# GCN layer reassociated as (A_norm·h)·Wᵀ: per-group projection stage removed, projection done in the output tail, staging buffers and semaphores reassigned

A Trainium2 kernel in raw Bass, reviewed for correctness before it was run.

## The reference

~~~python
import numpy as np
import jax
import jax.numpy as jnp
def _softmax(x, axis=-1):
    return jax.nn.softmax(x, axis=axis)
def _gelu(x):
    return jax.nn.gelu(x, approximate=True)
def _silu(x):
    return jax.nn.silu(x)
def _sigmoid(x):
    return jax.nn.sigmoid(x)
def _layernorm(x, axis=-1, eps=1e-05):
    m = jnp.mean(x, axis=axis, keepdims=True)
    v = jnp.var(x, axis=axis, keepdims=True)
    return (x - m) / jnp.sqrt(v + eps)
def _scatter_add(tgt, idx, src, axis=0):
    return tgt.at[idx].add(src)
def _segment_sum(src, seg, n):
    return jax.ops.segment_sum(src, seg, n)
kernel_name = 'mk_adj_preln_d1_adj_r2_a7ce50'
def setup_inputs(seed: int=0):
    np.random.seed(seed)
    _w = jnp.asarray
    def _rec_inputs():
        import jax
        import jax.numpy as jnp
        _gk = jax.random.key(seed)
        x = -0.0005207 + 1.001 * jax.random.normal(jax.random.fold_in(_gk, 1), (8192, 128), jnp.float32)
        _w = (1.0 + jnp.arange(8192, dtype=jnp.float32)) ** (-0.5)
        _w = _w / _w.mean()
        _pij = jnp.clip(0.000488281 * _w[:, None] * _w[None, :], 0.0, 1.0)
        _a = jax.random.uniform(jax.random.fold_in(_gk, 2), (8192, 8192)) < _pij
        _a = jnp.logical_or(_a, jnp.eye(8192, dtype=bool))
        _af = _a.astype(jnp.float32)
        _af = _af * jax.random.uniform(jax.random.fold_in(_gk, 3), (8192, 8192), jnp.float32, 0.05, 1)
        adj = _af
        return (x, adj)
    x, adj = _rec_inputs()
    def _L0_gnn_setup():
        import jax, jax.numpy as jnp
        import numpy as np
        N = 4096
        D_IN = 128
        D_OUT = 128
        key = jax.random.key(seed)
        k1, k2, k3 = jax.random.split(key, 3)
        x = jax.random.normal(k1, (N, D_IN), dtype=jnp.float32)
        adj = jax.random.uniform(k2, (N, N), dtype=jnp.float32)
        W = jax.random.normal(k3, (D_OUT, D_IN), dtype=jnp.float32) * (1.0 / np.sqrt(D_IN))
        return {'x': x, 'adj': adj, 'W': W}
    _L0_gnn_all = _L0_gnn_setup()
    _L0_gnn_in = {k: v for k, v in _L0_gnn_all.items() if k in ('W',)}
    del _L0_gnn_all
    return {'x': x, 'adj': adj, 'L0_gnn_W': _L0_gnn_in['W']}
def reference(x, adj, L0_gnn_W):
    import jax
    import jax.numpy as jnp
    def _L0_gnn_ref(x, adj, W):
        import jax, jax.numpy as jnp
        import numpy as np
        N = 4096
        D_IN = 128
        D_OUT = 128
        A_hat = adj + jnp.eye(adj.shape[0], dtype=adj.dtype)
        d_inv_sqrt = jnp.sum(A_hat, axis=1) ** (-0.5)
        A_norm = d_inv_sqrt[:, None] * A_hat * d_inv_sqrt[None, :]
        support = x @ W.T
        out = A_norm @ support
        return jax.nn.relu(out)
    h = jnp.maximum(_layernorm(x, axis=-1), 0.0)
    x = x + _L0_gnn_ref(h, adj, L0_gnn_W)
    return x
_drawn_inputs = setup_inputs
def setup_inputs(seed=0):
    import zlib
    import numpy as np
    out = dict(_drawn_inputs(seed))
    spreads = {}
    factors = {}
    for name, (base, spread) in spreads.items():
        noise = np.random.default_rng([zlib.crc32(name.encode()), seed]).standard_normal(out[name].shape)
        drawn = base * np.exp(spread * noise) if base else spread * noise
        out[name] = jnp.asarray(drawn.astype(out[name].dtype))
    for name, factor in factors.items():
        out[name] = (out[name] * factor).astype(out[name].dtype)
    return out
~~~

## The kernel before

This version passed the check below.

~~~python
import concourse.bass as bass
from concourse import mybir
from contextlib import ExitStack
F32 = mybir.dt.float32
ALU = mybir.AluOpType
ACT = mybir.ActivationFunctionType
AXX = mybir.AxisListType.X
P = 128
Q = 32
NQ = P // Q
SUB = 4
B = P * SUB
M = B // Q
BAND = 3
WIDER = 3
LEAD = 1
FIRST = 2
SLOTS = 17
PAIR = 2
NAT = 3
FETCH_LAG = 9
DEGREE_LAG = 0.75
PARK_LAG = 1.5
GATHER_APART = 2
NACC = BAND + 3
def last_held(i, groups):
    return min(i + BAND + (i % WIDER == 0), groups - 1)
class Plan:
    def __init__(self, groups):
        self.groups = groups
        self.loads, self.units, events = [], [], []
        at, where, arrived = 0.0, {}, []
        def event(pos, *what):
            events.append((pos, len(events), what))
        def load(i, j, summed, used):
            arrived.append(len(self.loads) + 1.0)
            self.loads.append((i, j, summed, used))
            return len(self.loads) - 1
        def products(blocks, start, span):
            nonlocal at
            n = len(blocks) * SUB
            for q in range(n):
                i, j = blocks[q // SUB]
                m = where[i, j]
                summed = self.loads[m][2]
                at = max(at, start + span * q / n, arrived[m])
                event(at, "unit", len(self.units))
                self.units.append((m, i, j, q % SUB))
                if q % SUB == SUB - 1:
                    if summed and j == last_held(i, groups):
                        if j < groups - 1:
                            event(at + PARK_LAG, "park", i)
                        else:
                            done.append((at + PARK_LAG, i))
        done = []
        lead = []
        for g in range(groups):
            held = [(i, g - 1) for i in range(g) if g - 1 <= last_held(i, groups)]
            off = held[1:][-LEAD:]
            held = lead + held[:len(held) - len(off)]
            lead = off
            left = [(g, j) for j in range(g)]
            far = [(g, j) for j in range(last_held(g, groups) + 1, groups)]
            near = [(g, j) for j in range(last_held(g, groups), g - 1, -1)]
            key = {b: (len(held) + m - 1) / (len(held) + len(left)) for m, b in enumerate(left)}
            key |= {b: (m + 0.5) / len(far) for m, b in enumerate(far)}
            for b in sorted(key, key=key.get) + near:
                where[b] = load(*b, True, b not in far)
                for s in range(SUB):
                    event(arrived[-1] + s / SUB, "sum", where[b], s)
            start = g * groups + 1.0
            for k, what in enumerate(("normalise", "hidden", "turn", "turned", "project", "raw")):
                event(start + 3 + k, what, g)
            products(held + left, start + 0.1, groups - 0.2)
            event((g + 1) * groups + 1.0, "fold", g)
            event((g + 1) * groups + 1.0 + DEGREE_LAG, "scale", g)
        g = groups
        products(lead, g * groups + 1.1, len(lead))
        again = [i for i in range(groups) if last_held(i, groups) < groups - 1]
        for i in again[:1] + again[:0:-1]:
            blocks = [(i, j) for j in range(last_held(i, groups) + 1, groups)]
            for b in blocks:
                where[b] = load(*b, False, True)
            if i == 0:
                products(blocks[:FIRST], at, FIRST)
                last = [(k, g - 1) for k in range(g) if k not in again]
                products(last, at, len(last))
                blocks = blocks[FIRST:]
            products(blocks, at, len(blocks))
            done.append((at + PARK_LAG, i))
        pos = 0
        for ready, i in sorted(done):
            pos = max(pos + GATHER_APART, ready)
            event(pos, "gather", i)
            event(pos + 1, "turn out", i)
            event(pos + 1.75, "finish", i)
            event(pos + 4, "store", i)
        self.timeline = [what for _, _, what in sorted(events)]
        last_use, first = {}, {}
        for pos, e in enumerate(self.timeline):
            m = e[1] if e[0] == "sum" else self.units[e[1]][0] if e[0] == "unit" else None
            if m is not None:
                last_use[m] = pos
        holds = [None] * SLOTS
        self.slots, self.evicted = [], []
        for n in range(len(self.loads)):
            s = min(range(SLOTS), key=lambda s: (-1, s) if holds[s] is None else (last_use[holds[s]], s))
            self.slots.append(s)
            self.evicted.append(holds[s])
            holds[s] = n
        after = {}
        for n, m in enumerate(self.evicted):
            at = -1 if m is None else min(last_use[m] + FETCH_LAG, len(self.timeline) - 1)
            after.setdefault(max([at] + [k for k in after]), []).append(n)
        merged = [("fetch", n) for n in after.get(-1, [])]
        for pos, e in enumerate(self.timeline):
            merged += [e] + [("fetch", n) for n in after.get(pos, [])]
        self.timeline = merged
def sums_on_act(far, i, n, s):
    if far:
        return True
    share = min(0.8 + 3 * max(i - 2, 0) / 16, 2.5)
    return s >= SUB - (int(share * (n + 1)) - int(share * n))
def gcn_kernel(nc, x, adj, w, out):
    N, D = x.shape
    G = N // B
    EPS = 1e-5
    plan = Plan(G)
    units, timeline = plan.units, plan.timeline
    x_v = x.rearrange("(g q t c) d -> g q c t d", q=NQ, t=SUB, c=Q)
    out_v = out.rearrange("(g q t c) d -> g q c t d", q=NQ, t=SUB, c=Q)
    block_v = adj.rearrange("(i m r) (j q c) -> i j q r m c", m=M, r=Q, q=NQ, c=P)
    far_v = adj.rearrange("(i q t r) (j c) -> i j q r t c", q=NQ, t=SUB, r=Q, c=B)
    assert Q * SUB == P and plan.groups * B == N
    ctx = ExitStack()
    with ctx:
        def sb(name, shape, dt=F32):
            return ctx.enter_context(nc.sbuf_tensor(name, shape, dt))
        def pb(name):
            return ctx.enter_context(nc.psum_tensor(name, [P, B], F32))
        def sem(name):
            return ctx.enter_context(nc.semaphore(name))
        A = [sb(f"A{r}", [P, M * P]) for r in range(SLOTS)]
        AT = [sb(f"AT{r}", [P, PAIR, B]) for r in range(NAT)]
        S = sb("S", [P, G, SUB, D])
        parked = sb("parked", [P, max(e[1] for e in timeline if e[0] == "park") + 1, B])
        near_sums = sb("near_sums", [P, 2, G, M])
        far_sums = sb("far_sums", [P, 2, SUB, G])
        near_sum = sb("near_sum", [P, M])
        far_sum = sb("far_sum", [P, SUB])
        same_row = sb("same_row", [P, Q])
        degree = sb("degree", [P, G, SUB])
        factor = sb("factor", [P, G, SUB])
        minus_half = sb("minus_half", [P, SUB])
        ident = sb("ident", [P, P])
        w_rows = sb("w_rows", [P, D])
        wT = sb("wT", [P, P])
        xg = sb("xg", [P, SUB, D])
        h = sb("h", [P, SUB, D])
        hT = sb("hT", [P, B])
        raw = sb("raw", [P, SUB, D])
        spare = sb("spare", [P, SUB, D])
        stats = sb("stats", [P, SUB, 6])
        moments = sb("moments", [P, SUB, 2])
        variance = sb("variance", [P, SUB])
        minus_mean = sb("minus_mean", [P, SUB])
        rstd = sb("rstd", [P, SUB])
        shift = sb("shift", [P, SUB])
        junk = sb("junk", [P, 2, B], mybir.dt.bfloat16)
        total, fin, x_out = hT, (spare, h), (xg, raw)
        acc = [pb(f"acc{r}") for r in range(NACC)]
        aux = pb("aux")
        fold = pb("fold")
        block_in = [sem(f"block_in{r}") for r in range(SLOTS)]
        w_in = sem("w_in")
        x_in = sem("x_in")
        x_out_in = [sem(f"x_out_in{r}") for r in range(2)]
        stored = [sem(f"stored{r}") for r in range(2)]
        ident_ready = sem("ident_ready")
        consts_ready = sem("consts_ready")
        wT_made = sem("wT_made")
        wT_ready = sem("wT_ready")
        eye_added = sem("eye_added")
        pair_ready = sem("pair_ready")
        multiplied = sem("multiplied")
        act_summed = sem("act_summed")
        dve_summed = sem("dve_summed")
        parked_ready = sem("parked_ready")
        stats_ready = sem("stats_ready")
        moments_ready = sem("moments_ready")
        var_ready = sem("var_ready")
        rstd_ready = sem("rstd_ready")
        shift_ready = sem("shift_ready")
        h_ready = sem("h_ready")
        h_turned = sem("h_turned")
        hT_ready = sem("hT_ready")
        projected = sem("projected")
        raw_ready = sem("raw_ready")
        same_row_ready = sem("same_row_ready")
        near_sum_ready = sem("near_sum_ready")
        folded = sem("folded")
        degree_ready = sem("degree_ready")
        factor_ready = sem("factor_ready")
        s_ready = sem("s_ready")
        total_ready = sem("total_ready")
        out_turned = sem("out_turned")
        relu_ready = sem("relu_ready")
        fin_ready = sem("fin_ready")
        group_of = [i for i, _, _, _ in plan.loads]
        def far(n):
            return not plan.loads[n][3]
        def on_act(n, s):
            return sums_on_act(far(n), group_of[n], n, s)
        act_sum_no, dve_sum_no = {}, {}
        for e in timeline:
            if e[0] == "sum":
                to = act_sum_no if on_act(*e[1:]) else dve_sum_no
                to[e[1:]] = len(to) + 1
        act_sums_by, dve_sums_by, diagonal_by = {}, {}, {}
        for (n, s), k in act_sum_no.items():
            act_sums_by[n] = k
        for (n, s), k in dve_sum_no.items():
            dve_sums_by[n] = k
        last_unit = {}
        for k, (n, i, j, t) in enumerate(units):
            last_unit[n] = k
        uses = []
        for n in range(len(plan.loads)):
            m = plan.evicted[n]
            uses.append(1 if m is None else uses[m] + 1)
        parks = [e[1] for e in timeline if e[0] == "park"]
        gathers = [e[1] for e in timeline if e[0] == "gather"]
        parks_of = set(parks)
        bank = {}
        starts = {}
        row_end = {}
        emptied_by = {}
        free = [(b, None) for b in range(NACC)]
        for e in timeline:
            if e[0] == "unit":
                k = e[1]
                row = units[k][1], plan.loads[units[k][0]][2]
                if row not in bank:
                    starts[row] = k
                    bank[row], emptied_by[row] = free.pop(0)
                row_end[row] = k
            elif e[0] in ("park", "gather"):
                free.append((bank[e[1], e[0] == "park" or e[1] not in parks_of], e))
        def block_there(eng, n):
            eng.wait_ge(block_in[plan.slots[n]], 16 * NQ * uses[n])
        def block_free(eng, n):
            m = plan.evicted[n]
            if m is None:
                return
            if m in act_sums_by:
                eng.wait_ge(act_summed, act_sums_by[m])
            if m in dve_sums_by:
                eng.wait_ge(dve_summed, dve_sums_by[m])
            if m in last_unit:
                eng.wait_ge(pair_ready, last_unit[m] // PAIR + 1)
        def load_quadrants(eng, n, quadrants):
            i, j = plan.loads[n][:2]
            for q in quadrants:
                to = A[plan.slots[n]][Q * q:Q * (q + 1), :]
                if far(n):
                    to, of = to.rearrange("r (t c) -> r t c", t=SUB), far_v[i, j, q]
                else:
                    to, of = to.rearrange("r (m c) -> r m c", m=M), block_v[i, j, q]
                eng.dma_start(to, of).then_inc(block_in[plan.slots[n]], 16)
        def by_node(rows):
            return rows.rearrange("f (q t c) -> f q t c", q=NQ, t=SUB)
        def nodes_in(eng, to, g, signal):
            for q in range(NQ):
                eng.dma_start(to[Q * q:Q * (q + 1)], x_v[g, q]).then_inc(signal, 16)
        block = ctx.enter_context(nc.Block())
        @block.sync
        def _(sp):
            sp.dma_start(w_rows[:], w[:, :]).then_inc(w_in, 16)
            nodes_in(sp, xg, 0, x_in)
            for n, (i, j, summed, used) in enumerate(plan.loads):
                if summed and n % G == G // 2 and n // G + 1 < G:
                    g = n // G + 1
                    sp.wait_ge(h_ready, g)
                    nodes_in(sp, xg, g, x_in)
                block_free(sp, n)
                load_quadrants(sp, n, (0, 1))
        @block.gpsimd
        def _(pool):
            nc.gpsimd.memset(ident[:], 0.0).then_inc(consts_ready, 1)
            pool.wait_ge(consts_ready, 1)
            nc.gpsimd.affine_select(out=ident[:], in_=ident[:], compare_op=ALU.not_equal, fill=1.0, base=0,
                                    pattern=[[-1, P]], channel_multiplier=1).then_inc(ident_ready, 1)
            nc.gpsimd.memset(minus_half[:], -0.5).then_inc(consts_ready, 1)
            pool.wait_ge(ident_ready, 1)
            pool.wait_ge(consts_ready, 2)
            eyes, fins = 0, 0
            for e in timeline:
                if e[0] == "sum" and plan.loads[e[1]][0] == plan.loads[e[1]][1]:
                    n, t = e[1:]
                    block_there(pool, n)
                    tile = A[plan.slots[n]][:].rearrange("p (q t c) -> p q t c", q=NQ, t=SUB)[
                        :, :, t, Q * t:Q * (t + 1)]
                    nc.gpsimd.tensor_tensor(out=tile, in0=tile, in1=ident[:].rearrange("p (q c) -> p q c", q=NQ),
                                            op=ALU.add).then_inc(eye_added, 1)
                elif e[0] == "normalise":
                    g = e[1]
                    pool.wait_ge(var_ready, g + 1)
                    if g >= 1:
                        pool.wait_ge(h_ready, g)
                    nc.gpsimd.tensor_tensor(out=rstd[:], in0=variance[:], in1=minus_half[:],
                                            op=ALU.pow).then_inc(rstd_ready, 1)
                    pool.wait_ge(rstd_ready, g + 1)
                    nc.gpsimd.tensor_tensor(out=shift[:], in0=minus_mean[:], in1=rstd[:],
                                            op=ALU.mult).then_inc(shift_ready, 1)
                elif e[0] == "scale":
                    g = e[1]
                    pool.wait_ge(degree_ready, g + 1)
                    nc.gpsimd.tensor_tensor(out=factor[:, g, :], in0=degree[:, g, :], in1=minus_half[:],
                                            op=ALU.pow).then_inc(factor_ready, 1)
                    pool.wait_ge(factor_ready, g + 1)
                    pool.wait_ge(raw_ready, g + 1)
                    nc.gpsimd.tensor_tensor(out=S[:, g], in0=raw[:],
                                            in1=factor[:, g, :].unsqueeze(2).broadcast_to([P, SUB, D]),
                                            op=ALU.mult).then_inc(s_ready, 1)
                elif e[0] == "finish":
                    pool.wait_ge(relu_ready, fins + 1)
                    pool.wait_ge(x_out_in[fins % 2], 16 * NQ * (fins // 2 + 1))
                    nc.gpsimd.tensor_tensor(out=fin[fins % 2][:], in0=fin[fins % 2][:], in1=x_out[fins % 2][:],
                                            op=ALU.add).then_inc(fin_ready, 1)
                    fins += 1
        @block.scalar
        def _(act):
            act.wait_ge(wT_made, 1)
            nc.scalar.copy(wT[:], aux[:, 0:P]).then_inc(wT_ready, 1)
            turned_out = fins = stores = 0
            for e in timeline:
                if e[0] == "fetch":
                    block_free(act, e[1])
                    load_quadrants(act, e[1], (2, 3))
                elif e[0] == "sum" and on_act(*e[1:]):
                    n, s = e[1:]
                    i, j = plan.loads[n][:2]
                    block_there(act, n)
                    if i == j:
                        act.wait_ge(eye_added, SUB * (i + 1))
                    if i >= 2:
                        act.wait_ge(degree_ready, i - 1)
                    no = act_sum_no[n, s]
                    if no > 2:
                        act.wait_ge(act_summed, no - 2)
                    if far(n):
                        nc.scalar.activation(junk[:, no % 2, :], A[plan.slots[n]][:, s * B:(s + 1) * B], ACT.Copy,
                                             accum_out=far_sums[:, i % 2, s, j:j + 1]).then_inc(act_summed, 1)
                    else:
                        for m in range(SUB * s, SUB * (s + 1)):
                            last = nc.scalar.activation(
                                junk[:, no % 2, m % SUB * P:(m % SUB + 1) * P],
                                A[plan.slots[n]][:, m * P:(m + 1) * P], ACT.Copy,
                                accum_out=near_sums[:, i % 2, j, m:m + 1])
                        last.then_inc(act_summed, 1)
                elif e[0] == "park":
                    i = e[1]
                    act.wait_ge(multiplied, row_end[i, True] + 1)
                    nc.scalar.copy(parked[:, i, :], acc[bank[i, True]][:]).then_inc(parked_ready, 1)
                elif e[0] == "hidden":
                    g = e[1]
                    act.wait_ge(shift_ready, g + 1)
                    for s in range(SUB):
                        last = nc.scalar.activation(h[:, s, :], xg[:, s, :], ACT.Relu, bias=shift[:, s:s + 1],
                                                    scale=rstd[:, s:s + 1])
                    last.then_inc(h_ready, 1)
                elif e[0] == "turned":
                    g = e[1]
                    act.wait_ge(h_turned, g + 1)
                    nc.scalar.copy(hT[:], aux[:]).then_inc(hT_ready, 1)
                elif e[0] == "raw":
                    g = e[1]
                    act.wait_ge(projected, g + 1)
                    if g >= 1:
                        act.wait_ge(s_ready, g)
                    nc.scalar.copy(raw[:], aux[:]).then_inc(raw_ready, 1)
                elif e[0] == "turn out":
                    if turned_out == 0:
                        act.wait_ge(s_ready, G)
                    if turned_out >= 2:
                        act.wait_ge(fin_ready, turned_out - 1)
                    nodes_in(act, x_out[turned_out % 2], e[1], x_out_in[turned_out % 2])
                    turned_out += 1
                elif e[0] == "finish":
                    i = e[1]
                    act.wait_ge(out_turned, fins + 1)
                    if fins >= 2:
                        act.wait_ge(stored[fins % 2], 16 * NQ * (fins // 2))
                    for s in range(SUB):
                        last = nc.scalar.activation(fin[fins % 2][:, s, :], aux[:, s * D:(s + 1) * D], ACT.Relu,
                                                    scale=factor[:, i, s:s + 1])
                    last.then_inc(relu_ready, 1)
                    fins += 1
                elif e[0] == "store":
                    act.wait_ge(fin_ready, stores + 1)
                    for q in range(NQ):
                        act.dma_start(out_v[e[1], q], fin[stores % 2][Q * q:Q * (q + 1)]).then_inc(
                            stored[stores % 2], 16)
                    stores += 1
            act.wait_ge(stored[0], 16 * NQ * (G // 2))
            act.wait_ge(stored[1], 16 * NQ * (G // 2))
        @block.vector
        def _(dve):
            dve.wait_ge(ident_ready, 1)
            nc.vector.tensor_reduce(same_row[:], ident[:].rearrange("p (q c) -> p c q", q=NQ), AXX,
                                    ALU.add).then_inc(same_row_ready, 1)
            fins = 0
            for e in timeline:
                if e[0] == "unit":
                    k = e[1]
                    n, i, j, t = units[k]
                    if t % PAIR:
                        continue
                    block_there(dve, n)
                    if i == j:
                        dve.wait_ge(eye_added, SUB * (i + 1))
                    if k >= PAIR * NAT:
                        dve.wait_ge(multiplied, k - PAIR * NAT + PAIR)
                    nc.vector.transpose(AT[k // PAIR % NAT][:].rearrange("p t (m r) -> p t m r", m=M),
                                        A[plan.slots[n]][:].rearrange("p (m t c) -> p t m c", m=M, t=SUB)[
                                            :, t:t + PAIR]).then_inc(pair_ready, 1)
                elif e[0] == "sum" and not on_act(*e[1:]):
                    n, s = e[1:]
                    i, j = plan.loads[n][:2]
                    block_there(dve, n)
                    if i == j:
                        dve.wait_ge(eye_added, SUB * (i + 1))
                    nc.vector.tensor_reduce(near_sums[:, i % 2, j, SUB * s:SUB * (s + 1)],
                                            A[plan.slots[n]][:, s * B:(s + 1) * B].rearrange(
                                                "p (m c) -> p m c", m=SUB),
                                            AXX, ALU.add).then_inc(dve_summed, 1)
                elif e[0] == "normalise":
                    g = e[1]
                    dve.wait_ge(x_in, 16 * NQ * (g + 1))
                    if g >= 1:
                        dve.wait_ge(h_ready, g)
                    for s in range(SUB):
                        last = nc.vector.bn_stats(stats[:, s, :], xg[:, s, :])
                    last.then_inc(stats_ready, 1)
                    dve.wait_ge(stats_ready, g + 1)
                    for s in range(SUB):
                        last = nc.vector.bn_aggr(moments[:, s, :], stats[:, s, :])
                    last.then_inc(moments_ready, 1)
                    dve.wait_ge(moments_ready, g + 1)
                    nc.vector.tensor_scalar(minus_mean[:], moments[:, :, 0], -1.0, None, ALU.mult)
                    nc.vector.tensor_scalar(variance[:], moments[:, :, 1], EPS, None, ALU.add).then_inc(var_ready, 1)
                elif e[0] == "fold":
                    g = e[1]
                    lasts = [n for n in range(len(plan.loads)) if group_of[n] == g and plan.loads[n][2]]
                    dve.wait_ge(act_summed, max(act_sums_by.get(n, 0) for n in lasts))
                    dve.wait_ge(dve_summed, max(dve_sums_by.get(n, 0) for n in lasts))
                    if g >= 1:
                        dve.wait_ge(folded, g)
                    ends = last_held(g, G) + 1
                    if ends < G:
                        nc.vector.tensor_reduce(far_sum[:], far_sums[:, g % 2, :, ends:G], AXX, ALU.add)
                    nc.vector.tensor_reduce(near_sum[:], near_sums[:, g % 2, 0:ends, :].rearrange("p j m -> p m j"),
                                            AXX, ALU.add).then_inc(near_sum_ready, 1)
                elif e[0] == "scale":
                    g = e[1]
                    dve.wait_ge(folded, g + 1)
                    if last_held(g, G) + 1 < G:
                        nc.vector.tensor_tensor(out=degree[:, g, :], in0=fold[:, 0:SUB], in1=far_sum[:],
                                                op=ALU.add).then_inc(degree_ready, 1)
                    else:
                        nc.vector.tensor_copy(degree[:, g, :], fold[:, 0:SUB]).then_inc(degree_ready, 1)
                elif e[0] == "gather":
                    i = e[1]
                    nodes = total[:].rearrange("f (t q c) -> f q t c", q=NQ, t=SUB)
                    if fins >= 1:
                        dve.wait_ge(out_turned, fins)
                    if i in parks_of:
                        dve.wait_ge(multiplied, row_end[i, False] + 1)
                        nc.vector.tensor_tensor(out=nodes, in0=by_node(acc[bank[i, False]][:]), in1=by_node(parked[:, i, :]),
                                                op=ALU.add).then_inc(total_ready, 1)
                    else:
                        dve.wait_ge(multiplied, row_end[i, True] + 1)
                        nc.vector.tensor_copy(nodes, by_node(acc[bank[i, True]][:])).then_inc(total_ready, 1)
                    fins += 1
        @block.tensor
        def _(pe):
            pe.wait_ge(w_in, 16)
            pe.wait_ge(ident_ready, 1)
            nc.tensor.transpose(aux[:, 0:P], w_rows[:], ident[:]).then_inc(wT_made, 1)
            fins = 0
            for e in timeline:
                if e[0] == "unit":
                    k = e[1]
                    n, i, j, t = units[k]
                    row = i, plan.loads[n][2]
                    if k == starts[row] and emptied_by[row]:
                        what, former = emptied_by[row]
                        if what == "park":
                            pe.wait_ge(parked_ready, parks.index(former) + 1)
                        else:
                            pe.wait_ge(total_ready, gathers.index(former) + 1)
                    if t == 0:
                        pe.wait_ge(s_ready, j + 1)
                    pe.wait_ge(pair_ready, k // PAIR + 1)
                    nc.tensor.matmul(acc[bank[row]][:], S[:, j, t, :], AT[k // PAIR % NAT][:, k % PAIR], start=k == starts[row],
                                     stop=k == row_end[row]).then_inc(multiplied, 1)
                elif e[0] == "turn":
                    g = e[1]
                    pe.wait_ge(h_ready, g + 1)
                    pe.wait_ge(wT_ready, 1)
                    if g >= 1:
                        pe.wait_ge(raw_ready, g)
                    for s in range(SUB):
                        last = nc.tensor.transpose(aux[:, s * P:(s + 1) * P], h[:, s, :], ident[:])
                    last.then_inc(h_turned, 1)
                elif e[0] == "project":
                    g = e[1]
                    pe.wait_ge(hT_ready, g + 1)
                    for s in range(SUB):
                        last = nc.tensor.matmul(aux[:, s * D:(s + 1) * D], hT[:, s * P:(s + 1) * P], wT[:],
                                                start=True, stop=True)
                    last.then_inc(projected, 1)
                elif e[0] == "fold":
                    g = e[1]
                    pe.wait_ge(near_sum_ready, g + 1)
                    pe.wait_ge(same_row_ready, 1)
                    for q in range(NQ):
                        last = nc.tensor.matmul(fold[Q * q:Q * (q + 1), 0:SUB], same_row[:],
                                                near_sum[:, SUB * q:SUB * (q + 1)], start=True, stop=True)
                    last.then_inc(folded, 1)
                elif e[0] == "turn out":
                    pe.wait_ge(total_ready, fins + 1)
                    if fins == 0:
                        pe.wait_ge(raw_ready, G)
                    else:
                        pe.wait_ge(relu_ready, fins)
                    for s in range(SUB):
                        last = nc.tensor.transpose(
                            aux[:, s * P:(s + 1) * P],
                            total[:, s * P:(s + 1) * P], ident[:])
                    last.then_inc(out_turned, 1)
                    fins += 1
def kernel(x, adj, L0_gnn_W):
    import numpy as np
    import concourse.bacc as bacc
    from concourse.bass_utils import run_bass_kernel_spmd
    nc = bacc.Bacc("TRN2", target_bir_lowering=False, num_devices=1, dynamic_dma_scratch_size=1024)
    arrays = {"x": np.ascontiguousarray(x), "adj": np.ascontiguousarray(adj), "w": np.ascontiguousarray(L0_gnn_W)}
    aps = [nc.dram_tensor(n, a.shape, mybir.dt.from_np(a.dtype), kind="ExternalInput").ap() for n, a in arrays.items()]
    out = nc.dram_tensor("out", arrays["x"].shape, F32, kind="ExternalOutput").ap()
    gcn_kernel(nc, *aps, out)
    return run_bass_kernel_spmd(nc, [arrays], core_ids=[0]).results[0]["out"]
~~~

## The change

The change moves the weight product from before the adjacency product to after it. Each group's normalised, rectified rows are written straight into `S`, scaled there by the inverse root of the degree, and used as the stationary operand. The matmul with `wT` at the end replaces the output transpose, because `total` already has features on partitions. This removes the per-group transpose, two PSUM copies and projection, and with them the `hT`, `h`, `raw` and `spare` buffers.

~~~diff
--- before.py
+++ after.py
@@ -68,10 +68,10 @@
                 where[b] = load(*b, True, b not in far)
                 for s in range(SUB):
                     event(arrived[-1] + s / SUB, "sum", where[b], s)
             start = g * groups + 1.0
-            for k, what in enumerate(("normalise", "hidden", "turn", "turned", "project", "raw")):
-                event(start + 3 + k, what, g)
+            event(start + 3, "normalise", g)
+            event(start + 4, "hidden", g)
             products(held + left, start + 0.1, groups - 0.2)
             event((g + 1) * groups + 1.0, "fold", g)
             event((g + 1) * groups + 1.0 + DEGREE_LAG, "scale", g)
         g = groups
@@ -91,9 +91,9 @@
         pos = 0
         for ready, i in sorted(done):
             pos = max(pos + GATHER_APART, ready)
             event(pos, "gather", i)
-            event(pos + 1, "turn out", i)
+            event(pos + 1, "project", i)
             event(pos + 1.75, "finish", i)
             event(pos + 4, "store", i)
         self.timeline = [what for _, _, what in sorted(events)]
         last_use, first = {}, {}
@@ -155,20 +155,18 @@
         ident = sb("ident", [P, P])
         w_rows = sb("w_rows", [P, D])
         wT = sb("wT", [P, P])
         xg = sb("xg", [P, SUB, D])
-        h = sb("h", [P, SUB, D])
-        hT = sb("hT", [P, B])
-        raw = sb("raw", [P, SUB, D])
-        spare = sb("spare", [P, SUB, D])
+        total = sb("total", [P, B])
+        x_out = (xg, sb("x_out", [P, SUB, D]))
+        fin = [sb(f"fin{r}", [P, SUB, D]) for r in range(2)]
         stats = sb("stats", [P, SUB, 6])
         moments = sb("moments", [P, SUB, 2])
         variance = sb("variance", [P, SUB])
         minus_mean = sb("minus_mean", [P, SUB])
         rstd = sb("rstd", [P, SUB])
         shift = sb("shift", [P, SUB])
         junk = sb("junk", [P, 2, B], mybir.dt.bfloat16)
-        total, fin, x_out = hT, (spare, h), (xg, raw)
         acc = [pb(f"acc{r}") for r in range(NACC)]
         aux = pb("aux")
         fold = pb("fold")
         block_in = [sem(f"block_in{r}") for r in range(SLOTS)]
@@ -191,20 +189,16 @@
         var_ready = sem("var_ready")
         rstd_ready = sem("rstd_ready")
         shift_ready = sem("shift_ready")
         h_ready = sem("h_ready")
-        h_turned = sem("h_turned")
-        hT_ready = sem("hT_ready")
-        projected = sem("projected")
-        raw_ready = sem("raw_ready")
         same_row_ready = sem("same_row_ready")
         near_sum_ready = sem("near_sum_ready")
         folded = sem("folded")
         degree_ready = sem("degree_ready")
         factor_ready = sem("factor_ready")
         s_ready = sem("s_ready")
         total_ready = sem("total_ready")
-        out_turned = sem("out_turned")
+        projected = sem("projected")
         relu_ready = sem("relu_ready")
         fin_ready = sem("fin_ready")
         group_of = [i for i, _, _, _ in plan.loads]
         def far(n):
@@ -317,10 +311,10 @@
                     pool.wait_ge(degree_ready, g + 1)
                     nc.gpsimd.tensor_tensor(out=factor[:, g, :], in0=degree[:, g, :], in1=minus_half[:],
                                             op=ALU.pow).then_inc(factor_ready, 1)
                     pool.wait_ge(factor_ready, g + 1)
-                    pool.wait_ge(raw_ready, g + 1)
-                    nc.gpsimd.tensor_tensor(out=S[:, g], in0=raw[:],
+                    pool.wait_ge(h_ready, g + 1)
+                    nc.gpsimd.tensor_tensor(out=S[:, g], in0=S[:, g],
                                             in1=factor[:, g, :].unsqueeze(2).broadcast_to([P, SUB, D]),
                                             op=ALU.mult).then_inc(s_ready, 1)
                 elif e[0] == "finish":
                     pool.wait_ge(relu_ready, fins + 1)
@@ -331,9 +325,9 @@
         @block.scalar
         def _(act):
             act.wait_ge(wT_made, 1)
             nc.scalar.copy(wT[:], aux[:, 0:P]).then_inc(wT_ready, 1)
-            turned_out = fins = stores = 0
+            projects = fins = stores = 0
             for e in timeline:
                 if e[0] == "fetch":
                     block_free(act, e[1])
                     load_quadrants(act, e[1], (2, 3))
@@ -365,31 +359,21 @@
                 elif e[0] == "hidden":
                     g = e[1]
                     act.wait_ge(shift_ready, g + 1)
                     for s in range(SUB):
-                        last = nc.scalar.activation(h[:, s, :], xg[:, s, :], ACT.Relu, bias=shift[:, s:s + 1],
+                        last = nc.scalar.activation(S[:, g, s, :], xg[:, s, :], ACT.Relu, bias=shift[:, s:s + 1],
                                                     scale=rstd[:, s:s + 1])
                     last.then_inc(h_ready, 1)
-                elif e[0] == "turned":
-                    g = e[1]
-                    act.wait_ge(h_turned, g + 1)
-                    nc.scalar.copy(hT[:], aux[:]).then_inc(hT_ready, 1)
-                elif e[0] == "raw":
-                    g = e[1]
-                    act.wait_ge(projected, g + 1)
-                    if g >= 1:
-                        act.wait_ge(s_ready, g)
-                    nc.scalar.copy(raw[:], aux[:]).then_inc(raw_ready, 1)
-                elif e[0] == "turn out":
-                    if turned_out == 0:
-                        act.wait_ge(s_ready, G)
-                    if turned_out >= 2:
-                        act.wait_ge(fin_ready, turned_out - 1)
-                    nodes_in(act, x_out[turned_out % 2], e[1], x_out_in[turned_out % 2])
-                    turned_out += 1
+                elif e[0] == "project":
+                    if projects == 0:
+                        act.wait_ge(h_ready, G)
+                    if projects >= 2:
+                        act.wait_ge(fin_ready, projects - 1)
+                    nodes_in(act, x_out[projects % 2], e[1], x_out_in[projects % 2])
+                    projects += 1
                 elif e[0] == "finish":
                     i = e[1]
-                    act.wait_ge(out_turned, fins + 1)
+                    act.wait_ge(projected, fins + 1)
                     if fins >= 2:
                         act.wait_ge(stored[fins % 2], 16 * NQ * (fins // 2))
                     for s in range(SUB):
                         last = nc.scalar.activation(fin[fins % 2][:, s, :], aux[:, s * D:(s + 1) * D], ACT.Relu,
@@ -472,9 +456,9 @@
                 elif e[0] == "gather":
                     i = e[1]
                     nodes = total[:].rearrange("f (t q c) -> f q t c", q=NQ, t=SUB)
                     if fins >= 1:
-                        dve.wait_ge(out_turned, fins)
+                        dve.wait_ge(projected, fins)
                     if i in parks_of:
                         dve.wait_ge(multiplied, row_end[i, False] + 1)
                         nc.vector.tensor_tensor(out=nodes, in0=by_node(acc[bank[i, False]][:]), in1=by_node(parked[:, i, :]),
                                                 op=ALU.add).then_inc(total_ready, 1)
@@ -503,43 +487,26 @@
                         pe.wait_ge(s_ready, j + 1)
                     pe.wait_ge(pair_ready, k // PAIR + 1)
                     nc.tensor.matmul(acc[bank[row]][:], S[:, j, t, :], AT[k // PAIR % NAT][:, k % PAIR], start=k == starts[row],
                                      stop=k == row_end[row]).then_inc(multiplied, 1)
-                elif e[0] == "turn":
-                    g = e[1]
-                    pe.wait_ge(h_ready, g + 1)
-                    pe.wait_ge(wT_ready, 1)
-                    if g >= 1:
-                        pe.wait_ge(raw_ready, g)
-                    for s in range(SUB):
-                        last = nc.tensor.transpose(aux[:, s * P:(s + 1) * P], h[:, s, :], ident[:])
-                    last.then_inc(h_turned, 1)
-                elif e[0] == "project":
-                    g = e[1]
-                    pe.wait_ge(hT_ready, g + 1)
-                    for s in range(SUB):
-                        last = nc.tensor.matmul(aux[:, s * D:(s + 1) * D], hT[:, s * P:(s + 1) * P], wT[:],
-                                                start=True, stop=True)
-                    last.then_inc(projected, 1)
                 elif e[0] == "fold":
                     g = e[1]
                     pe.wait_ge(near_sum_ready, g + 1)
                     pe.wait_ge(same_row_ready, 1)
                     for q in range(NQ):
                         last = nc.tensor.matmul(fold[Q * q:Q * (q + 1), 0:SUB], same_row[:],
                                                 near_sum[:, SUB * q:SUB * (q + 1)], start=True, stop=True)
                     last.then_inc(folded, 1)
-                elif e[0] == "turn out":
+                elif e[0] == "project":
                     pe.wait_ge(total_ready, fins + 1)
                     if fins == 0:
-                        pe.wait_ge(raw_ready, G)
+                        pe.wait_ge(wT_ready, 1)
                     else:
                         pe.wait_ge(relu_ready, fins)
                     for s in range(SUB):
-                        last = nc.tensor.transpose(
-                            aux[:, s * P:(s + 1) * P],
-                            total[:, s * P:(s + 1) * P], ident[:])
-                    last.then_inc(out_turned, 1)
+                        last = nc.tensor.matmul(aux[:, s * D:(s + 1) * D], total[:, s * P:(s + 1) * P], wT[:],
+                                                start=True, stop=True)
+                    last.then_inc(projected, 1)
                     fins += 1
 def kernel(x, adj, L0_gnn_W):
     import numpy as np
     import concourse.bacc as bacc
~~~

## The check

The check is the build for the chip, then a run in the instruction-level simulator with its race detector on. The run must end, and the outputs must be finite and agree with the reference within bounds. The ways it can end:

A. it passes
B. a data race: two accesses to the same memory (SBUF, PSUM or DRAM) that nothing orders, a PSUM bank conflict among them
C. a semaphore race: a wait that different increments can meet, or an increment or clear that is not ordered with a wait and can change what the wait sees
D. deadlock or hang: instructions wait on each other for ever, whether the build finds the cycle, the simulator stops, or the run times out
E. NaN or inf turns up in an output or on the way
F. wrong values: finite, but they differ from the reference by more than the check allows
G. a read of memory that was never written or still holds another tile's data, or an access out of bounds
H. the build refuses the kernel: no space, an operand or instruction that the hardware rules do not allow, or a check of the builder such as low-precision accumulation
I. the chip stops the program with an error

## The review, before the run

**Algebra and layout.** `acc` accumulates `S[:, j, t, :]`ᵀ·`AT`, so it holds [D_in, nodes]. The gather permutes columns to (t q c). `matmul(aux[:, s*D:(s+1)*D], total[:, s*P:(s+1)*P], wT[:])` gives [nodes, D_out], with partition Q·q+c. That is the layout the old transposes produced and the one `x_v` and `out_v` use. Row scale and ReLU still come afterwards. All is fp32, so only rounding moves.

**S.** ACT writes all four `S[:, g, s, :]` slices, and the last increments `h_ready`. Pool waits `h_ready, g + 1` and multiplies in place, element for element. PE waits `s_ready, j + 1`. Each group region is written once per stage, and PE reads only other groups meanwhile. Every element is written before it is read.

**xg reused as x_out[0].** The first `project` on ACT waits `act.wait_ge(h_ready, G)`. The 16 increments come from ACT's earlier `hidden` events, so there is no self-wait deadlock. Count 16 follows `shift_ready` 16, then `var_ready` 16, then DVE's `x_in` wait and its bn_stats reads, so the last readers and the last load are done. `x_out[1]` is now its own tensor, so dropping the `s_ready, G` wait is sound. Later reuse waits `fin_ready, projects - 1`.

**factor in the finish.** ACT no longer waits on `s_ready` directly. Every row ends with column j = G-1, both in `last` (rows 12 to 15) and in the `again` rows. PE therefore waits `s_ready` 16 before that row's last `multiplied`. The chain `multiplied`, `total_ready`, `projected` carries the order to ACT, so `factor` is ordered.

**aux bank.** The only early users are the weight transpose and ACT's copy. The first late writer waits `wT_ready, 1`, which covers both the read of `aux` and the contents of `wT`. Later writers wait `relu_ready, fins`. Four `start=True` matmuls on disjoint columns, each complete in itself, are safe under the bank-wide clearing rule.

**total and fin.** DVE waits `projected, fins` before overwriting `total`; PE waits `total_ready, fins + 1`. `fin` keeps its `stored`, `relu_ready` and `fin_ready` protocol and no longer aliases a live buffer. `projected` now has one increment per output group and one producer.

**normalise chain.** `variance`, `minus_mean`, `rstd` and `shift` keep their `h_ready, g` guards. The `normalise` and `hidden` positions are unchanged.

**PE ordering lost with the old stages.** `fold` is rewritten for g+1 only after `near_sum_ready`, and the units with j = g have already waited `s_ready, g + 1`, which follows DVE's read. The `acc` banks depend only on relative event order, which is unchanged.

**Fetch placement, the least trusted place.** `last_use[m] + FETCH_LAG` counts timeline indices, and four events per group vanish at start+5 to start+8. A fetch can therefore move later relative to its first consumer. If it passed ACT's own `sum` of that block, ACT would wait on its own unissued DMA.

Slot choice uses only order, so `evicted` is unchanged. In group 10 near start+7, about 9 band blocks and 5 waiting left blocks occupy 14 of 17 slots. The evicted block was then last used roughly 3 to 4 load times earlier. Each load time holds 4 sums and about 3.5 units, so the gap is about 22 to 30 events, against a lag of 9 and a loss of at most 4. Groups 4, 7, 8, 12 and 13 give similar or better slack. In the tail `turn out` becomes `project` one for one, so distances there hold.

**Space and names.** Five 2 KiB-per-partition buffers replace five others. Four semaphores go, and none of the removed names is still used. Shapes and dtypes match those of the old projection matmul.

Chances: A 91%, B 3%, C 1%, D 2%, E 0.5%, F 1%, G 0.5%, H 0.5%, I 0.5%.

Forecast: A.

## The result

The version passed the check.

## Which parts matter

Each of these was run through the same check:

- the change without its part at lines 195 to 206 (from `h_turned = sem("h_turned")`) of the kernel before: passed the check

## Why

**Numbers.** Multiplying by `wT` on the right commutes with the row scale and with the sum over nodes, so the product can move behind the adjacency product. `acc` holds features on partitions. `total[:, s * P:(s + 1) * P]` is therefore already the stationary operand that a projection needs, with input features as the contraction. The gather's column order (t q c) puts node (q, t, c) of the group on partition Q·q+c of slice t, as the old transposes did. ReLU and `scale=factor[:, i, s:s + 1]` still follow. Passing `w_rows` in place of `wT` would fit all shapes, since both sides are 128 wide, and would give wrong values (not run).

**`S` written twice.** ACT writes `S[:, g, s, :]` and raises `h_ready` on the last of four slices. Pool waits `pool.wait_ge(h_ready, g + 1)` and multiplies in place, element onto itself. PE waits `pe.wait_ge(s_ready, j + 1)`, never `h_ready`, so it cannot meet unscaled rows. Each group has its own region, so `hidden` needs no guard against earlier matmuls. A single shared `S` buffer would have needed one.

**`xg` as `x_out[0]`.** `act.wait_ge(h_ready, G)` stands before the first tail DMA. `h_ready` reaches 16 only after the chain `x_in`, `stats_ready`, `moments_ready`, `var_ready`, `rstd_ready` and `shift_ready` for the last group. That covers the last load of `xg` and its last readers on DVE and ACT. The old wait on `s_ready` also protected `raw`, which was `x_out[1]`. The new `x_out` is its own tensor, so the weaker wait suffices. Keeping an alias to a buffer that Pool still reads would have needed an order after Pool's last read.

**`factor`.** ACT now has no direct wait on `s_ready` before `finish`. The order comes through PE. Rows 0 to 11 are multiplied again up to column 15, and rows 12 to 15 end with column 15, so PE has passed `s_ready` 16 before it closes any row that is gathered. Then `multiplied`, `total_ready` and `projected` lead to ACT.

**`aux`.** Its users are now the weight transpose, ACT's copy to `wT`, and the tail. The first tail `project` waits `wT_ready, 1`; later ones wait `relu_ready, fins`. The `wT_ready` wait used to sit in `turn`, and the change moves it rather than losing it. The four matmuls write separate columns and each is a complete group. By the Trainium skill's "PSUM — Partial Sum Buffer" page, a starting matmul clears status bits across the bank but leaves the data, so earlier columns survive.

**`projected`.** It was raised once per input group. It is now raised once per gathered row, 16 times. ACT waits `fins + 1` and DVE waits `fins` before rewriting `total`. The `project` events that raise it exist only in the tail, so no earlier count leaks in.

**Fetch order.** `FETCH_LAG` counts timeline entries, and four entries per group are gone. A fetch can therefore fall later against the sums. If ACT's `sum` of a block came earlier in ACT's code than ACT's own fetch of quadrants 2 and 3, the sum would wait for DMAs standing behind it: a deadlock. The run ended, so this did not happen at lag 9.

**What the evidence settles.** The version with the semaphore declarations left as they were also passed, so that part of the change is only cleanup. No run removes a wait. Which waits are strictly needed, and how many entries the fetch lag has to spare, stay open.

## On a chip

The pass does not show that the rearranged tail is faster, nor how it behaves at the chip's real timing. The Trainium skill's PSUM page says that two engines on one bank and quadrant at once raise an error on the chip. By the code, `aux` is guarded against this by `wT_made`, `wT_ready`, `projected` and `relu_ready`, but no chip run is shown.

## The review in hindsight

The forecast was right. What decided it was following each removed wait to what it had protected: `h_ready, G` against the last use of `xg`, the `wT_ready` wait moved to the first `project`, and `factor` ordered through PE's `s_ready` 16.

Two steps are weaker than they read. "Five 2 KiB-per-partition buffers replace five others" holds only if the untouched `xg` is counted on both sides: `h`, `hT`, `raw` and `spare` go, and `total`, `x_out` and two `fin` tensors come. The space conclusion stands.

The fetch argument, "the gap is about 22 to 30 events", is an estimate over a few groups, not a count over every load. It named the right place to distrust, and the run confirms the outcome but not the margin.

## What to carry to other kernels

When a stage is deleted, list every wait it held and ask what else that wait ordered: a shared PSUM bank, a reused input buffer, a scale read far downstream. Each order that is still needed must reappear as a direct wait, as an explicit drain or as a chain that can be quoted. When a schedule measures distance in list entries, deleting entries moves other work, so check that no engine's wait comes before its own DMA that would satisfy it. If a semaphore keeps its name but changes its meaning, recount its increments and waits from zero.
